# A change to a kernel

A Trainium2 kernel in Tile for eight cores. Each change is traced through the code before it is run; then its result is given, and at the end why.

## The inputs

From the reference program:

~~~python
kernel_name = 'mk_recurrent_d1_jaxref_r4_7fabcd'
_drawn_inputs = setup_float32
def setup_float32(seed: int=0):
    np.random.seed(seed)
    _w = jnp.asarray
    def _L0_attn_setup():
        import jax, jax.numpy as jnp
        import numpy as np
        B, S, D = (4, 512, 256)
        SCALE = 1.0 / np.sqrt(D)
        key = jax.random.key(0)
        k1, k2, k3 = jax.random.split(key, 3)
        x = jax.random.normal(k1, (B, S, D), dtype=jnp.float32)
        bound = 1.0 / np.sqrt(D)
        W_qk = jax.random.uniform(k2, (D, D), minval=-bound, maxval=bound, dtype=jnp.float32)
        W_v = jax.random.uniform(k3, (D, D), minval=-bound, maxval=bound, dtype=jnp.float32)
        alibi_slope = jnp.full((1,), 0.5, dtype=jnp.float32)
        return {'x': x, 'W_qk': W_qk, 'W_v': W_v, 'alibi_slope': alibi_slope}
    _L0_attn_in = _L0_attn_setup()
    def _L0_ffn_setup():
        import math
        import jax, jax.numpy as jnp
        import numpy as np
        B, S, D, F, E = (8, 512, 256, 1024, 8)
        CAPACITY_FACTOR = 1.0
        key = jax.random.key(0)
        k1, k2, k3, k4 = jax.random.split(key, 4)
        x = jax.random.normal(k1, (B, S, D), dtype=jnp.float32)
        Wr = jax.random.normal(k2, (D, E), dtype=jnp.float32) * (1.0 / math.sqrt(D))
        W1 = jax.random.normal(k3, (E, D, F), dtype=jnp.float32) * (1.0 / math.sqrt(D))
        W2 = jax.random.normal(k4, (E, F, D), dtype=jnp.float32) * (1.0 / math.sqrt(F))
        return {'x': x, 'Wr': Wr, 'W1': W1, 'W2': W2}
    _L0_ffn_in = _L0_ffn_setup()
    _d = {'L0_attn_x': _L0_attn_in['x'], 'L0_attn_W_qk': _L0_attn_in['W_qk'], 'L0_attn_W_v': _L0_attn_in['W_v'], 'L0_attn_alibi_slope': _L0_attn_in['alibi_slope'], 'L0_ffn_Wr': _L0_ffn_in['Wr'], 'L0_ffn_W1': _L0_ffn_in['W1'], 'L0_ffn_W2': _L0_ffn_in['W2']}
    _x0 = _d['L0_attn_x']
    _d['L0_attn_x'] = jax.random.normal(jax.random.fold_in(jax.random.key(0), 1), (2, 2048, 256), dtype=_x0.dtype)
    del _x0
    return _d
def setup_float32(seed=0):
    import zlib
    import numpy as np
    out = dict(_drawn_inputs(seed))
    spreads = {}
    factors = {'L0_attn_W_qk': 3.262}
    for name, (base, spread) in spreads.items():
        noise = np.random.default_rng([zlib.crc32(name.encode()), seed]).standard_normal(out[name].shape)
        drawn = base * np.exp(spread * noise) if base else spread * noise
        out[name] = jnp.asarray(drawn.astype(out[name].dtype))
    for name, factor in factors.items():
        out[name] = (out[name] * factor).astype(out[name].dtype)
    return out
def setup_inputs():
    return {k: jnp.asarray(v).astype(jnp.bfloat16) for k, v in setup_float32(0).items()}
~~~

## The kernel

This version passes the check below. Parts that the changes do not touch are left out, as marked.

~~~python
import numpy as np
import concourse.bass as bass
from concourse import mybir
from concourse.libnrt import PhysicalAddress
from concourse.replica_groups import logical_to_physical_core_id, get_dma_mask_from_physical
BF = mybir.dt.bfloat16
F32 = mybir.dt.float32
I32 = mybir.dt.int32
ALU = mybir.AluOpType
ACT = mybir.ActivationFunctionType
AX = mybir.AxisListType
ENG = mybir.EngineType
D = 256
F = 1024
E = 8
CAP = 512
EPS = 1e-5
PHASES = (0, 1, 2, 3)
BANKS = {"b": 3, "t": 2, "m": 2}
DIRECT = (2, 3)
def input_shard_spec():
    ax = ("core_a", "core_b", "hbm")
    return {"L0_ffn_W1": (ax, None, None), "L0_ffn_W2": (ax, None, None)}
def _percore():
    t = np.zeros((8, 8), np.float32)
    for c in range(8):
        t[c, 0] = c - 8
        t[c, 1] = -128 * (c % 4)
        t[c, 2] = c // 4
        t[c, 3:7] = [16 * (c // 4) + 4 * j + c % 4 for j in range(4)]
    return t
class _Plan:
    def __init__(self):
        self.ops, self.writer, self.readers = [], {}, {}
    def __call__(self, engs, fn, r="", w="", dur=0.0, pre=0.0, lat=0.0, ps=None, bias=0.0):
        if isinstance(engs, str):
            engs = {engs: dur}
        r, w = r.split(), w.split()
        i = len(self.ops)
        deps = sorted({p for k in r for p in self.writer[k]})
        self.ops.append(dict(i=i, engs=engs, fn=fn, deps=deps, pre=pre, lat=lat, ps=ps, bias=bias, r=r, w=w))
        for k in r:
            self.readers.setdefault(k, []).append(i)
        for k in w:
            self.writer.setdefault(k, []).append(i)
            if k in ("rxq", "stq"):
                self.writer[k] = [i]
        return i
    def order(self, free, bufs, look=0.08, xlat=0.17, slat=None):
        ops = self.ops
        slat = slat or {}
        n = len(ops)
        succ = [[] for _ in ops]
        for o in ops:
            for d in o["deps"]:
                succ[d].append(o["i"])
        prio = [0.0] * n
        for i in range(n - 1, -1, -1):
            o = ops[i]
            m = min(o["engs"].values())
            prio[i] = m + o["lat"] + o["bias"] + max([prio[s] + ops[s]["pre"] + 0.12 for s in succ[i]] + [0.0])
        end, eng, start = {}, {}, {}
        free = dict(free)
        slots = {t: [0.0] * b for t, b in bufs.items()}
        held = {t: [] for t in bufs}
        todo = set(range(n))
        out = []
        while todo:
            cands = []
            for i in todo:
                o = ops[i]
                if any(d not in end for d in o["deps"]):
                    continue
                slot = 0.0
                if o["ps"]:
                    tag, name = o["ps"]
                    q = held[tag]
                    if len(q) >= bufs[tag]:
                        rs = self.readers.get(q[-bufs[tag]], [])
                        if any(x not in end for x in rs):
                            continue
                        slot = max([end[x] for x in rs]) + xlat
                best = None
                for e, d in o["engs"].items():
                    t = max(free.get(e, 0.0), slot)
                    for p in o["deps"]:
                        t = max(t, end[p] + ops[p]["lat"] + o["pre"] + (xlat if eng[p] != e else slat.get(e, 0.1)))
                    if best is None or t + d < best[0] + best[2]:
                        best = (t, e, d)
                cands.append((best[0], -prio[i], i, best))
            if not cands:
                raise RuntimeError("no operation can start")
            t0 = min(c[0] for c in cands)
            _, _, i, (t, e, d) = min((c for c in cands if c[0] <= t0 + look), key=lambda c: (c[1], c[0]))
            start[i], end[i], eng[i] = t, t + d, e
            free[e] = t + d
            if ops[i]["ps"]:
                held[ops[i]["ps"][0]].append(ops[i]["ps"][1])
            todo.discard(i)
            out.append(i)
        out.sort(key=lambda i: (start[i], i))
        return [(ops[i], eng[i], start[i], end[i]) for i in out]
def kernel(tc, ins, outs):
    nc = tc.nc
    x, out = ins["L0_attn_x"], outs[0]
    xf = x[:, :, :].rearrange("b s d -> (b s) d")
    of = out[:, :, :].rearrange("b s d -> (b s) d")
    pid = nc.sync.partition_id()
    pcore = nc.inline_tensor(_percore(), name="pcore_tab")
    with (
        tc.sbuf_pool(name="sb", bufs=1) as sb,
        tc.tile_pool(name="dr", bufs=1, space=bass.MemoryType.DRAM) as dr,
# ... lines 113 to 116 left out
    ):
        V, S, G, T = nc.vector, nc.scalar, nc.gpsimd, nc.tensor
        eng_of = {"v": V, "s": S, "g": G, "t": T}
        tiles = {}
        def new(name, shape, dtype=F32):
            tiles[name] = sb.tile(shape, dtype, name=name)
            return tiles[name]
        def bank(tag, name, shape, dtype=F32):
            tiles[name] = {"b": pb, "t": pt, "m": pm}[tag].tile(shape, dtype, name=name, tag=tag)
            return tiles[name]
        st_own, em_own = new("st_own", [128, 8]), new("em_own", [128, 4])
        st_all, em_all = new("st_all", [128, 8, 8]), new("em_all", [128, 8, 4])
        fin = [new(f"fin{j}", [128, 8, D], BF) for j in range(4)]
        gbuf = dr.tile([4, 8, 128, D], BF, name="gbuf")
        def iota(t, pattern, mul):
            G.iota(t[:], pattern=pattern, base=0, channel_multiplier=mul, allow_small_or_imprecise_dtypes=True)
        pmi = new("pmi", [128, 128])
        iota(pmi, [[1, 128]], -1)
        iota8 = new("iota8", [128, 8])
# ... lines 136 to 140 left out
        ) as cc:
            sem_e, sem_g, sem_f, sem_s = cc.sems[0], cc.sems[1:5], cc.sems[5:10], cc.sems[10]
            with tc.manual_schedule(engines={ENG.PE, ENG.Activation, ENG.DVE, ENG.Pool}):
# ... lines 144 to 152 left out
                for h in range(2):
                    nc.sync.dma_start(out=xo[h][:], in_=xv[bass.ds(bsel, 1), bass.ds(ksel, 1), :, 2 * h:2 * h + 2].rearrange("b k p j d -> (b k p) j d"))
                pc = new("pc", [128, 8])
                nc.sync.dma_start(out=pc[:], in_=pcore[bass.ds(pid, 1), :].broadcast_to([128, 8]))
                xb = [new(f"xb{c}", [128, 4, D], BF) for c in range(4)]
                xbs = xf[bass.ds(bsel * 2048, 2048), :].rearrange("(c t p) d -> c p t d", t=4, p=128)
                wqk = new("wqk", [128, 2, D], BF)
                w1 = [new(f"w1_{h}", [128, 2, 512], BF) for h in range(2)]
                w1s = ins["L0_ffn_W1"][0, :, :].rearrange("(a p) (h f) -> h p a f", p=128, h=2)
                for h in range(2):
                    nc.sync.dma_start(out=w1[h][:], in_=w1s[h])
                nc.sync.dma_start(out=wqk[:], in_=ins["L0_attn_W_qk"][:, :].rearrange("(a p) e -> p a e", p=128))
                nc.sync.dma_start(out=xb[0][:], in_=xbs[0])
                w2 = new("w2", [128, 8, D], BF)
                wv = new("wv", [128, 2, D], BF)
                warm = new("warm", [128, 512], BF)
                V.memset(warm[:], 0.0)
                wact = new("wact", [128, 2])
                V.memset(wact[:], 1.0)
                S.activation(out=wact[:, 0:1], in_=wact[:, 0:1], func=ACT.Sqrt)
                wp = pw.tile([128, 512], F32, name="wp")
                def keep_clock(n):
                    for _ in range(n):
                        T.matmul(wp[:], lhsT=warm[:, 0:128], rhs=warm[:], start=True, stop=True)
# ... lines 177 to 211 left out
                def centered(dst_ps, w, blk):
                    for a in range(2):
                        T.matmul(dst_ps, lhsT=(cent if a == blk else negj)[:], rhs=w[:, a, :], start=(a == 0), stop=(a == 1))
# ... lines 215 to 225 left out
                sloff = new("sloff", [128, 4])
                V.tensor_scalar(out=sloff[:], in0=offs[:], scalar1=slope[:], scalar2=None, op0=ALU.mult)
                op = _Plan()
                def released(key, at):
                    op("x" + key, None, w=key, dur=0.0, pre=0.0, lat=at)
                for k, at in (("xo0", 3.65), ("xo1", 4.05), ("pc", 4.25), ("w1_0", 5.05), ("w1_1", 5.85), ("wqk", 6.25), ("xb0", 7.05)):
                    released(k, at)
                def affine(e, out_, in_, scale, bias_):
                    if e == "s":
                        S.activation(out=out_, in_=in_, func=ACT.Identity, scale=scale, bias=bias_)
                    else:
                        eng_of[e].tensor_scalar(out=out_, in0=in_, scalar1=scale, scalar2=bias_, op0=ALU.mult, op1=ALU.add)
                def copy(e, out_, in_):
                    if e == "s":
                        S.copy(out_, in_)
                    else:
                        eng_of[e].tensor_copy(out_, in_)
                def evac(src, dst, r, w, shape_view, engs):
                    op(engs, lambda e: copy(e, shape_view(dst), tiles[src][:]), r=r, w=w)
                def transposes(name, src, n, r):
                    def fn(e):
                        ps = bank("t", name, [128, n, 128], BF)
                        for t in range(n):
                            T.transpose(ps[:, t, :], src(t), ident[:])
                    op("t", fn, r=r, w=name, dur=(0.107 if name.startswith("xops") else 0.066) * n, ps=("t", name))
                EV = {"v": 0.33, "s": 0.48}
                xoT = [new(f"xoT{h}", [128, 2, 2, 128], BF) for h in range(2)]
                mvo = new("mvo", [128, 4, 2])
                def stats(t):
                    st = new(f"st{t}", [128, 6])
                    def a(e):
                        V.bn_stats(out=st[:], in_=xown[t])
                    def b(e):
                        V.bn_aggr(out=mvo[:, t, :], in_=st[:])
                    op("v", a, r=f"xo{t // 2}", w=f"st{t}", dur=0.34)
                    op("v", b, r=f"st{t}", w="mvo", dur=0.07)
                for h in range(2):
                    transposes(f"xops{h}", lambda i, h=h: xo[h][:, i % 2, (i // 2) * 128:(i // 2 + 1) * 128], 4, f"xo{h}")
                    op({"s": 0.48}, lambda e, h=h: copy(e, xoT[h][:].rearrange("p a t q -> p (a t) q"), tiles[f"xops{h}"][:]), r=f"xops{h}", w=f"xoT{h}")
                for t in range(4):
                    stats(t)
                def logits(e):
                    lg = bank("m", "lg", [128, 4, E])
                    for j in range(4):
                        for i in range(4):
                            T.matmul(lg[:, j, :], lhsT=xoT[j // 2][:, i // 2, j % 2, :], rhs=(wrh, wrl)[i % 2][:, i // 2, :], start=(i == 0), stop=(i == 3))
                op("t", logits, r="xoT0 xoT1", w="lg", dur=0.52, ps=("m", "lg"))
                rso, nbo = st_own[:, 0:4], st_own[:, 4:8]
                std = new("std", [128, 4])
                op("s", lambda e: S.activation(out=std[:], in_=mvo[:, :, 1], func=ACT.Sqrt, bias=epsb[:]), r="mvo", w="std", dur=0.19)
                op("s", lambda e: S.activation(out=wact[:, 1:2], in_=wact[:, 1:2], func=ACT.Exp), r="std", w="exptab", dur=1.37)
                op("v", lambda e: V.reciprocal(out=rso, in_=std[:]), r="std", w="rso", dur=0.09)
                op("v", lambda e: V.scalar_tensor_tensor(out=nbo, in0=mvo[:, :, 0], scalar=-1.0, in1=rso, op0=ALU.mult, op1=ALU.mult), r="rso mvo", w="nbo", dur=0.07)
                lmx = new("lmx", [128, 4])
                cand = new("cand", [128, 4, E])
                op("v", lambda e: V.tensor_reduce(out=lmx[:], in_=tiles["lg"][:], axis=AX.X, op=ALU.max), r="lg", w="lmx", dur=0.1)
                for j in range(4):
                    op("v", lambda e, j=j: V.scalar_tensor_tensor(out=cand[:, j, :], in0=tiles["lg"][:, j, :], scalar=lmx[:, j:j + 1], in1=iota8[:], op0=ALU.is_equal, op1=ALU.mult), r="lg lmx", w="cand", dur=0.07)
                state = {}
                def argmax(e):
                    state["em"] = V.tensor_reduce(out=em_own[:], in_=cand[:], axis=AX.X, op=ALU.min)
                op("v", argmax, r="cand", w="em", dur=0.1)
                def share(e, all_, own, sem):
                    inc = cc.remote_dma_broadcast_einops(all_[:], own[:], remote_sem=sem, repeat="R p f -> S p R f")
                    cc.wait_inc(sem, inc, acquire=[all_[:]])
                def share_experts(e):
                    share(e, em_all, em_own, sem_e)
                    def after(dma):
                        tc.add_manual_dep(dma.ins, state["em"].ins.name, mybir.DependencyInfo(mybir.DependencyClass.Sync, mybir.DependencyReason.DATA), reason="load behind the exchange")
                    for c in range(1, 4):
                        after(nc.sync.dma_start(out=xb[c][:], in_=xbs[c]))
                    after(nc.sync.dma_start(out=w2[:], in_=ins["L0_ffn_W2"][0, :, :].rearrange("(a p) d -> p a d", p=128)))
                    after(nc.sync.dma_start(out=wv[:], in_=ins["L0_attn_W_v"][:, :].rearrange("(a p) e -> p a e", p=128)))
                op("g", lambda e: share(e, st_all, st_own, sem_s), r="nbo rso", w="sents", dur=0.05)
                op("d", None, r="sents", w="exs", pre=0.25, dur=0.14, lat=0.25)
                op("g", share_experts, r="em sents", w="sent", dur=0.05)
                op("d", None, r="sent", w="ex", pre=0.25, dur=0.14, lat=0.25)
                prev = "ex"
                for k, t in (("xb1", 0.8), ("xb2", 0.8), ("xb3", 0.8), ("w2", 1.6), ("wv", 0.4)):
                    op("d", None, r="sent " + prev, w=k, pre=0.8 if prev == "ex" else -0.7, dur=t, lat=0.75)
                    prev = k
                bias = [new(f"bias{o}", [128, 512]) for o in range(4)]
                for o in range(4):
                    op({"s": 0.71, "v": 0.46, "g": 0.75}, lambda e, o=o: affine(e, bias[o][:], rel[:], slope[:], sloff[:, o:o + 1]), r="em" if o else "", w=f"bias{o}" if o else "braw")
                npc = new("npc", [128, 1])
                pen = new("pen", [128, 512])
# ... lines 312 to 319 left out
                def first_slot(e):
                    T.matmul(bank("b", "bps", [32, 1])[:], lhsT=sc[:, 0:32], rhs=ones[:], start=True, stop=True)
                def column_table(e):
                    ct = bank("b", "ct", [32, 129])
                    T.matmul(ct[:, 128:129], lhsT=m33[:, 0:32], rhs=ones[:], start=True, stop=True)
                    T.matmul(ct[:, 0:128], lhsT=dm[:], rhs=tri[:], start=True, stop=True)
                op("t", first_slot, r="sc", w="bps", dur=0.04, ps=("b", "bps"))
                op("t", column_table, r="m dm", w="ct", dur=0.12, ps=("b", "ct"))
                bnd = new("bnd", [32, 1])
                op("v", lambda e: V.tensor_copy(bnd[:], tiles["bps"][:]), r="bps", w="bnd", dur=0.07)
                op("s", lambda e: S.copy(tab[:, 0:129], tiles["ct"][:]), r="ct", w="tab", dur=0.16)
                ge = [new(f"ge{h}", [32, w_], BF) for h, w_ in ((0, 128), (1, 384))]
                for h, sl, d in ((0, slice(0, 128), 0.14), (1, slice(128, 512), 0.31)):
                    op("v", lambda e, h=h, sl=sl: V.tensor_scalar(out=ge[h][:], in0=iotas[:, sl], scalar1=bnd[:, 0:1], scalar2=None, op0=ALU.is_ge), r="bnd", w=f"ge{h}", dur=d)
                dv = {}
                def slots_0(e):
                    dps = bank("b", "dps0", [128, 1, 130])
                    T.matmul(dps[:, 0, :], lhsT=ge[0][:], rhs=tab[:], start=True, stop=True)
                def slots_1(e):
                    dps = bank("b", "dps1", [128, 3, 130])
                    for t in range(3):
                        T.matmul(dps[:, t, :], lhsT=ge[1][:, t * 128:(t + 1) * 128], rhs=tab[:], start=True, stop=True)
# ... lines 342 to 361 left out
                NO = {"v": 0.26, "s": 0.49, "g": 0.53}
# ... lines 363 to 370 left out
                def query(a):
                    def fn(e):
                        ps = bank("b", f"qps{a}", [128, 512])
                        for kk in range(2):
                            T.matmul(ps[:], lhsT=wqk[:, kk, a * 128:(a + 1) * 128], rhs=xnoT[kk][:].rearrange("p t q -> p (t q)"), start=(kk == 0), stop=(kk == 1))
                    return fn
                for a in range(2):
                    op("t", query(a), r="xnoT0 xnoT1 wqk", w=f"qps{a}", dur=0.5, ps=("b", f"qps{a}"))
                    op({"s": 0.48, "v": 0.6}, lambda e, a=a: S.mul(qT[a][:], tiles[f"qps{a}"][:], 1.0 / 16.0) if e == "s" else V.tensor_scalar(out=qT[a][:], in0=tiles[f"qps{a}"][:], scalar1=1.0 / 16.0, scalar2=None, op0=ALU.mult), r=f"qps{a}", w=f"qT{a}")
                lsh = [new(f"lsh{i}", [128, 4, E]) for i in range(3)]
                hp = new("hp", [128, 4])
                hsum, hinv = new("hsum", [128, 4]), new("hinv", [128, 4])
                op("v", lambda e: V.tensor_tensor(out=lsh[0][:], in0=tiles["lg"][:], in1=lmx[:].unsqueeze(2).broadcast_to([128, 4, E]), op=ALU.subtract), r="lg lmx", w="lsh0", dur=0.1)
                op("v", lambda e: V.tensor_tensor(out=lsh[1][:], in0=lsh[0][:], in1=rso.unsqueeze(2).broadcast_to([128, 4, E]), op=ALU.mult), r="lsh0 rso", w="lsh1", dur=0.1)
                op("s", lambda e: S.activation(out=lsh[2][:], in_=lsh[1][:], func=ACT.Exp), r="lsh1 exptab", w="lsh2", dur=0.12)
                op("v", lambda e: V.tensor_reduce(out=hsum[:], in_=lsh[2][:], axis=AX.X, op=ALU.add), r="lsh2", w="hsum", dur=0.1)
                op("v", lambda e: V.reciprocal(out=hinv[:], in_=hsum[:]), r="hsum", w="hinv", dur=0.09)
                op("v", lambda e: V.scalar_tensor_tensor(out=hp[:], in0=hinv[:], scalar=0.5, in1=rso, op0=ALU.mult, op1=ALU.mult), r="hinv rso", w="hp", dur=0.07)
                s2 = st_all[:].rearrange("p (b k) s -> p b k s", b=2)
                sdf, sst = new("sdf", [128, 4, 8]), new("sst", [128, 4, 8])
# ... lines 391 to 401 left out
                wvT = new("wvT", [128, 2, D], BF)
                transposes("wvps", lambda i: wv[:, i % 2, (i // 2) * 128:(i // 2 + 1) * 128], 4, "wv")
                op(EV, lambda e: copy(e, wvT[:].rearrange("p a (b q) -> p (a b) q", b=2), tiles["wvps"][:]), r="wvps", w="wvT")
                emf, oh, oho = new("emf", [128, 32]), new("oh", [128, E, 32], BF), new("oho", [128, 4, E], BF)
                op({"v": 0.09}, lambda e: V.tensor_copy(emf[:].rearrange("p (b j k) -> p b j k", b=2, j=4), em_v), r="ex", w="emf")
                op({"v": 0.34}, lambda e: V.tensor_tensor(out=oh[:], in0=emf[:].unsqueeze(1).broadcast_to([128, E, 32]), in1=iota8[:].unsqueeze(2).broadcast_to([128, E, 32]), op=ALU.is_equal), r="emf", w="oh")
                op({"v": 0.1}, lambda e: V.tensor_tensor(out=oho[:], in0=em_own[:].unsqueeze(2).broadcast_to([128, 4, E]), in1=iota8[:].unsqueeze(1).broadcast_to([128, 4, E]), op=ALU.is_equal), r="em", w="oho")
                before, e128 = new("before", [32, 4]), new("e128", [128, 4])
                op({"v": 0.07}, lambda e: V.tensor_scalar(out=before[:], in0=pc[0:32, 3:7], scalar1=iota32[:], scalar2=None, op0=ALU.is_gt), r="pc em", w="before")
                op({"v": 0.07}, lambda e: V.tensor_scalar(out=e128[:], in0=em_own[:], scalar1=128.0, scalar2=1024.0, op0=ALU.mult, op1=ALU.add), r="em", w="e128")
                def column_counts(e):
                    cps = bank("m", "cps", [32, E])
                    for q in range(E):
                        T.matmul(cps[:, q:q + 1], lhsT=oh[:, q, :], rhs=ones[:], start=True, stop=True)
# ... lines 416 to 418 left out
                def ranks(e):
                    rk = bank("m", "rk", [128, 4, E])
                    flat = rk[:].rearrange("p j e -> p (j e)")
                    T.matmul(flat, lhsT=strict[:], rhs=oho[:].rearrange("p j e -> p (j e)"), start=True, stop=False)
                    T.matmul(flat, lhsT=ones32[0:32, :], rhs=ccol[:].rearrange("p j e -> p (j e)"), start=False, stop=True)
# ... lines 424 to 438 left out
                def up(t, h):
                    def fn(e):
                        ps = bank("b", f"hps{t}{h}", [128, 4, 128])
                        for fb in range(4):
                            for a in range(2):
                                T.matmul(ps[:, fb, :], lhsT=w1c[h][:, a, fb * 128:(fb + 1) * 128], rhs=xeT[t][:, a, :], start=(a == 0), stop=(a == 1))
                    return fn
                def relu(t, h):
                    def fn(e):
                        if e == "s":
                            S.activation(out=hT[t][h][:], in_=tiles[f"hps{t}{h}"][:], func=ACT.Relu)
                        else:
                            V.tensor_scalar(out=hT[t][h][:], in0=tiles[f"hps{t}{h}"][:], scalar1=0.0, scalar2=None, op0=ALU.max)
                    return fn
                def down(t):
                    def fn(e):
                        ps = bank("m", f"yps{t}", [128, D])
                        for fb in range(8):
                            T.matmul(ps[:], lhsT=hT[t][fb // 4][:, fb % 4, :], rhs=w2[:, fb, :], start=(fb == 0), stop=(fb == 7))
                    return fn
                def send(t):
                    def fn(e):
                        inc = cc.remote_dma_broadcast_einops(gbuf[t], gs[t][:], remote_sem=sem_g[t], repeat="R p f -> S R p f")
                        state[f"sent{t}"] = inc
                    return fn
# ... lines 464 to 473 left out
                def attend_out(j):
                    def project(e):
                        oT = state[f"oT{j}"]
                        ps = bank("m", f"spo{j}", [128, D])
                        for a in range(2):
                            T.matmul(ps[:], lhsT=oT[:, a, :], rhs=wvT[:, a, :], start=(a == 0), stop=(a == 1))
                    op("t", project, r=f"oT{j} wvT" + (f" gg{j}" if j in DIRECT else ""), w=f"spo{j}", dur=0.27, ps=("m", f"spo{j}"))
                sn = [new(f"sn{j}", [128, D], BF) for j in range(4)]
                for j in range(4):
# ... lines 483 to 488 left out
                    def score(c, j=j):
                        def fn(e):
                            ps = bank("b", f"sps{j}{c}", [128, 512])
                            for a in range(2):
                                T.matmul(ps[:], lhsT=qT[a][:, j * 128:(j + 1) * 128], rhs=xnT[c][a][:].rearrange("p t q -> p (t q)"), start=(a == 0), stop=(a == 1))
                        return fn
                    for c in range(nch):
                        op("t", score(c), r=f"qT0 qT1 xnT{c}", w=f"sps{j}{c}", dur=0.52, ps=("b", f"sps{j}{c}"))
                        op("v", lambda e, c=c, j=j, sbf=sbf, mx=mx: V.tensor_tensor_reduce(out=sbf[:, c, :], in0=tiles[f"sps{j}{c}"][:], in1=bias[j - c][:], scale=1.0, scalar=-3.0e38, op0=ALU.add, op1=ALU.max, accum_out=mx[:, c:c + 1]), r=f"sps{j}{c} bias{j - c}", w=f"sbf{j}", dur=0.61)
                    op("v", lambda e, mx=mx, nmx=nmx: V.tensor_reduce(out=nmx[:], in_=mx[:], axis=AX.X, op=ALU.max, negate=True), r=f"sbf{j}", w=f"nmx{j}", dur=0.07)
                    op("s", lambda e, p=p, sbf=sbf, nmx=nmx, l=l: S.activation(out=p[:].rearrange("p a b -> p (a b)"), in_=sbf[:].rearrange("p a b -> p (a b)"), func=ACT.Exp, bias=nmx[:], accum_out=l[:]), r=f"sbf{j} nmx{j} exptab", w=f"p{j}", dur=0.29 + 0.425 * nch)
                    op("v", lambda e, rl=rl, l=l: V.reciprocal(out=rl[:], in_=l[:]), r=f"p{j}", w=f"rl{j}", dur=0.07)
                    op("v", lambda e, rl=rl, rlh=rlh, j=j: V.tensor_tensor(out=rlh[:], in0=rl[:], in1=hp[:, j:j + 1], op=ALU.mult), r=f"rl{j} hp", w=f"rlh{j}", dur=0.07)
                    for c in range(nch):
                        nm = f"pps{j}{c}"
                        transposes(nm, lambda b, p=p, c=c: p[:, 4 * c + b, :], 4, f"p{j}")
                        op(EV, lambda e, pT=pT, c=c, nm=nm: copy(e, pT[:, 4 * c:4 * c + 4, :], tiles[nm][:]), r=nm, w=f"pT{j}")
                    def values(a, j=j, nch=nch, pT=pT):
                        def fn(e):
                            ps = bank("m", f"ops{j}", [128, 2, 128]) if a == 0 else tiles[f"ops{j}"]
                            for kb in range(4 * nch):
                                T.matmul(ps[:, a, :], lhsT=xn[kb // 4][:, kb % 4, a * 128:(a + 1) * 128], rhs=pT[:, kb, :], start=(kb == 0), stop=(kb == 4 * nch - 1))
                        return fn
# ... lines 512 to 515 left out
                    state[f"oT{j}"] = oT
                    state[f"rlh{j}"] = rlh
                    if j not in DIRECT:
                        attend_out(j)
                        op({"s": 0.36, "v": 0.39}, lambda e, j=j, rlh=rlh: S.activation(out=sn[j][:], in_=tiles[f"spo{j}"][:], func=ACT.Copy, scale=rlh[:]) if e == "s" else V.tensor_scalar(out=sn[j][:], in0=tiles[f"spo{j}"][:], scalar1=rlh[:], scalar2=None, op0=ALU.mult), r=f"spo{j} rlh{j}", w=f"sn{j}")
                op.writer["rxq"] = op.writer["stq"] = []
                gflat = gbuf[:].rearrange("t r p d -> (t r p) d")
                def gather(j):
                    def fn(e):
                        if j == PHASES[0]:
                            for t in range(4):
                                cc.wait_inc(sem_g[t], state[f"sent{t}"], acquire=[gbuf[t]])
                        G.indirect_dma_start(out=gt[j][:], out_offset=None, in_=gflat, in_offset=bass.IndirectOffsetOnAxis(ap=cidx[:, j:j + 1], axis=0), oob_is_err=False)
                    return fn
                for i, j in enumerate(PHASES):
                    op("g", gather(j), r="gr0 gr1 gr2 gr3 cidx" + (f" gtq{PHASES[i - 1]}" if i else ""), w=f"gtq{j}", dur=0.96)
                    op("d", None, r=f"gtq{j}", w=f"gt{j}", pre=0.5, dur=0.19, lat=0.75)
                    thn, pr, pr2 = (new(f"{nm}{j}", [128, D], BF) for nm in ("thn", "pr", "prs"))
                    op("s", lambda e, j=j, thn=thn: S.activation(out=thn[:], in_=gt[j][:], func=ACT.Tanh, scale=hp[:, j:j + 1]), r=f"gt{j} hp exptab", w=f"thn{j}", dur=0.4)
                    if j in DIRECT:
                        op("v", lambda e, j=j, thn=thn, pr=pr: V.scalar_tensor_tensor(out=pr[:], in0=thn[:], scalar=1.0, in1=gt[j][:], op0=ALU.add, op1=ALU.mult), r=f"thn{j} gt{j}", w=f"gg{j}", dur=0.34)
                        attend_out(j)
                        op("v", lambda e, j=j, pr=pr, pr2=pr2: V.scalar_tensor_tensor(out=pr2[:], in0=tiles[f"spo{j}"][:], scalar=state[f"rlh{j}"][:], in1=pr[:], op0=ALU.mult, op1=ALU.mult), r=f"spo{j} rlh{j} gg{j}", w=f"prs{j}", dur=0.4)
                    else:
                        op("v", lambda e, j=j, pr=pr: V.tensor_tensor(out=pr[:], in0=sn[j][:], in1=gt[j][:], op=ALU.mult), r=f"sn{j} gt{j}", w=f"pr{j}", dur=0.2)
# ... lines 541 to 543 left out
                    for q in range(2):
                        op("rx", None, r=f"snd{j} rxq", w=f"rxq rx{j}{q}", dur=0.6)
                        op(f"u{j}{q}", None, r=f"rx{j}{q}", w=f"iss{j}{q}", dur=0.7)
                        op("store", None, r=f"iss{j}{q} stq", w=f"stq st{j}{q}", dur=0.63)
                        op(f"e{j}{q}", None, r=f"st{j}{q}", w=f"end{j}{q}", dur=1.3)
                plan = op.order({"t": 4.0, "v": 3.6, "s": 3.6, "g": 3.1, "d": 6.0}, BANKS, slat={"t": 0.0})
                last = 4.0
                for o, e, t0, t1 in plan:
                    if e == "t":
                        gap = t0 - last
                        if t0 < 13.0 and gap > 0.45:
                            keep_clock(int((gap - 0.1) / 0.3))
                        last = t1
                    if o["fn"]:
                        o["fn"](e)
            ov = of.rearrange("(b j k p) d -> j b p k d", b=2, j=4, k=4)
            def pieces(j):
                if j != PHASES[-1]:
                    return [(sem_f[j], slice(0, 128))]
                return [(sem_f[j], slice(0, 64)), (sem_f[4], slice(64, 128))]
            for arm in tc.SwitchCoreId([ENG.Pool, ENG.SP]):
# ... lines 565 to 584 left out
~~~

## The check

Each version is built for the chip and then run in the instruction-level simulator with its race detector on. The run must end, and the outputs must be finite and agree with the reference within bounds. A version can fail by a data race, a semaphore race, a deadlock, NaN or inf, wrong values, a read of memory that it has not written, or a refusal by the build. The simulator fills memory that was never written with NaN and refuses most reads of bytes that still belong to an earlier tile. Tile gives a tile its slot at its first write; tiles of one tag take their slots in the order in which the code first writes them, while other ready work may be reordered; a deadlock over slots is found when the kernel is built. The race detector takes semaphore waits and drains, with what follows from them, as order. Queue order serves between TensorE's matmuls and transposes, except in the row-tile case below; on another engine it does not order a compute instruction's write after an earlier compute instruction's read, whatever the distance. It also counts as data races, when nothing orders them, two engines on one PSUM bank and 32-partition quadrant, reads included; two matmuls from different row tiles of one tiling mode into one bank and quadrant; and two Pool instructions in which different Q7 cores both read or both write the same 16 partitions, the cores being counted from each operand's start partition. A wait on an engine's compute instruction covers its earlier compute instructions. Most reads of SBUF or PSUM bytes last written under another tensor's name are refused, padding included.

## Change 1, to the kernel above

~~~diff
--- before.py
+++ after.py
@@ -16,8 +16,8 @@
 CAP = 512
 EPS = 1e-5
 PHASES = (0, 1, 2, 3)
-BANKS = {"b": 3, "t": 2, "m": 2}
-DIRECT = (2, 3)
+BANKS = {'b': 2, 't': 3, 'm': 2}
+DIRECT = (3,)
 def input_shard_spec():
     ax = ("core_a", "core_b", "hbm")
     return {"L0_ffn_W1": (ax, None, None), "L0_ffn_W2": (ax, None, None)}
@@ -29,6 +29,17 @@
         t[c, 2] = c // 4
         t[c, 3:7] = [16 * (c // 4) + 4 * j + c % 4 for j in range(4)]
     return t
+ORDER = """
+38g 11v 7t 13v 42g 9t 15v 8s 17v 10v 12v 14v 16v k2 19t 18v 20s 21s 23v 24v 25v 26v k1 74t 27v 22v 28v 83v 29g 84s 31g 76t 82g 85v 43v 75s 138g 39v
+86t 77s 40g 78t 45v 87s 100v 46v 80t 47v 136g 101v 79s 44v 41g 88t 81s 48t 89v 102g 103s 50v 137v k1 49t 90t 104g 52v 51s 53v 105s 54t 141t 91v 134t
+112g 113s 106t 56v 139v 55t 58v 135s 110g 107v 108t 111s 59v 118g 57v 109v 92t 119s 62v 60g 66v 114t 93s 63v 116t 70v 67v 71v 117s 115v 120g 192t 142v
+129s 121v 64g 94v 222t 193v 126s 122t 127s 223v 124t 128g 152t 123s 207t 68g 153v 125v 154t 194v 208v 195s 143t 72g 130t 155v 162t 156t 131s 163v 205t
+144v 140v 157s 145v 95v 146v 148v 198t 149v 96s 206v 172t 266s 164t 173v 166t 199v 165v 182t 158t 167s 183v 147v 150v 209v 151v 196v 97v 210s 184t 98v
+159v 99v 174t 160g 185v 168t 175s 197v 211v 212v 176t 169s 186t 170g 177s 132t 187s 178t 133v 188t 179s 180g 226t 189s 224t 190g 227v 213t 225v 215t
+214s 245t 216v 247t 228v 246v 229s 200t 201t 248v 243t 267g 202v 249t 244v 203t 250v 217t 204s 232t 230v 251v 231v 234t 252s 233v 236t 235v 218t 282g
+237v 270v 238t 219v 297g 220t 269s 253v 255t 254v 221s 257t 271v 312g 259t 256v 258s 239t 285v 284s 272v 260v 261t 240s 286v 299s 262v 241t 287v 263t
+242s 300v 314s 301v 264t 315v 302v 265s 316t 317v 318v
+"""
 class _Plan:
     def __init__(self):
         self.ops, self.writer, self.readers = [], {}, {}
@@ -46,60 +57,6 @@
             if k in ("rxq", "stq"):
                 self.writer[k] = [i]
         return i
-    def order(self, free, bufs, look=0.08, xlat=0.17, slat=None):
-        ops = self.ops
-        slat = slat or {}
-        n = len(ops)
-        succ = [[] for _ in ops]
-        for o in ops:
-            for d in o["deps"]:
-                succ[d].append(o["i"])
-        prio = [0.0] * n
-        for i in range(n - 1, -1, -1):
-            o = ops[i]
-            m = min(o["engs"].values())
-            prio[i] = m + o["lat"] + o["bias"] + max([prio[s] + ops[s]["pre"] + 0.12 for s in succ[i]] + [0.0])
-        end, eng, start = {}, {}, {}
-        free = dict(free)
-        slots = {t: [0.0] * b for t, b in bufs.items()}
-        held = {t: [] for t in bufs}
-        todo = set(range(n))
-        out = []
-        while todo:
-            cands = []
-            for i in todo:
-                o = ops[i]
-                if any(d not in end for d in o["deps"]):
-                    continue
-                slot = 0.0
-                if o["ps"]:
-                    tag, name = o["ps"]
-                    q = held[tag]
-                    if len(q) >= bufs[tag]:
-                        rs = self.readers.get(q[-bufs[tag]], [])
-                        if any(x not in end for x in rs):
-                            continue
-                        slot = max([end[x] for x in rs]) + xlat
-                best = None
-                for e, d in o["engs"].items():
-                    t = max(free.get(e, 0.0), slot)
-                    for p in o["deps"]:
-                        t = max(t, end[p] + ops[p]["lat"] + o["pre"] + (xlat if eng[p] != e else slat.get(e, 0.1)))
-                    if best is None or t + d < best[0] + best[2]:
-                        best = (t, e, d)
-                cands.append((best[0], -prio[i], i, best))
-            if not cands:
-                raise RuntimeError("no operation can start")
-            t0 = min(c[0] for c in cands)
-            _, _, i, (t, e, d) = min((c for c in cands if c[0] <= t0 + look), key=lambda c: (c[1], c[0]))
-            start[i], end[i], eng[i] = t, t + d, e
-            free[e] = t + d
-            if ops[i]["ps"]:
-                held[ops[i]["ps"][0]].append(ops[i]["ps"][1])
-            todo.discard(i)
-            out.append(i)
-        out.sort(key=lambda i: (start[i], i))
-        return [(ops[i], eng[i], start[i], end[i]) for i in out]
 def kernel(tc, ins, outs):
     nc = tc.nc
     x, out = ins["L0_attn_x"], outs[0]
@@ -157,19 +114,19 @@
                 xb = [new(f"xb{c}", [128, 4, D], BF) for c in range(4)]
                 xbs = xf[bass.ds(bsel * 2048, 2048), :].rearrange("(c t p) d -> c p t d", t=4, p=128)
                 wqk = new("wqk", [128, 2, D], BF)
+                nc.sync.dma_start(out=wqk[:], in_=ins["L0_attn_W_qk"][:, :].rearrange("(a p) e -> p a e", p=128))
+                nc.sync.dma_start(out=xb[0][:], in_=xbs[0])
                 w1 = [new(f"w1_{h}", [128, 2, 512], BF) for h in range(2)]
                 w1s = ins["L0_ffn_W1"][0, :, :].rearrange("(a p) (h f) -> h p a f", p=128, h=2)
                 for h in range(2):
                     nc.sync.dma_start(out=w1[h][:], in_=w1s[h])
-                nc.sync.dma_start(out=wqk[:], in_=ins["L0_attn_W_qk"][:, :].rearrange("(a p) e -> p a e", p=128))
-                nc.sync.dma_start(out=xb[0][:], in_=xbs[0])
                 w2 = new("w2", [128, 8, D], BF)
                 wv = new("wv", [128, 2, D], BF)
                 warm = new("warm", [128, 512], BF)
                 V.memset(warm[:], 0.0)
                 wact = new("wact", [128, 2])
                 V.memset(wact[:], 1.0)
-                S.activation(out=wact[:, 0:1], in_=wact[:, 0:1], func=ACT.Sqrt)
+                S.activation(out=wact[:, 0:1], in_=wact[:, 0:1], func=ACT.Ln)
                 wp = pw.tile([128, 512], F32, name="wp")
                 def keep_clock(n):
                     for _ in range(n):
@@ -228,7 +185,7 @@
                 op = _Plan()
                 def released(key, at):
                     op("x" + key, None, w=key, dur=0.0, pre=0.0, lat=at)
-                for k, at in (("xo0", 3.65), ("xo1", 4.05), ("pc", 4.25), ("w1_0", 5.05), ("w1_1", 5.85), ("wqk", 6.25), ("xb0", 7.05)):
+                for k, at in (("xo0", 3.65), ("xo1", 4.05), ("pc", 4.25), ("wqk", 5.05), ("xb0", 5.8), ("w1_0", 6.6), ("w1_1", 7.4)):
                     released(k, at)
                 def affine(e, out_, in_, scale, bias_):
                     if e == "s":
@@ -261,7 +218,7 @@
                     op("v", b, r=f"st{t}", w="mvo", dur=0.07)
                 for h in range(2):
                     transposes(f"xops{h}", lambda i, h=h: xo[h][:, i % 2, (i // 2) * 128:(i // 2 + 1) * 128], 4, f"xo{h}")
-                    op({"s": 0.48}, lambda e, h=h: copy(e, xoT[h][:].rearrange("p a t q -> p (a t) q"), tiles[f"xops{h}"][:]), r=f"xops{h}", w=f"xoT{h}")
+                    op({"s": 0.48, "v": 0.33}, lambda e, h=h: copy(e, xoT[h][:].rearrange("p a t q -> p (a t) q"), tiles[f"xops{h}"][:]), r=f"xops{h}", w=f"xoT{h}")
                 for t in range(4):
                     stats(t)
                 def logits(e):
@@ -271,10 +228,9 @@
                             T.matmul(lg[:, j, :], lhsT=xoT[j // 2][:, i // 2, j % 2, :], rhs=(wrh, wrl)[i % 2][:, i // 2, :], start=(i == 0), stop=(i == 3))
                 op("t", logits, r="xoT0 xoT1", w="lg", dur=0.52, ps=("m", "lg"))
                 rso, nbo = st_own[:, 0:4], st_own[:, 4:8]
-                std = new("std", [128, 4])
-                op("s", lambda e: S.activation(out=std[:], in_=mvo[:, :, 1], func=ACT.Sqrt, bias=epsb[:]), r="mvo", w="std", dur=0.19)
-                op("s", lambda e: S.activation(out=wact[:, 1:2], in_=wact[:, 1:2], func=ACT.Exp), r="std", w="exptab", dur=1.37)
-                op("v", lambda e: V.reciprocal(out=rso, in_=std[:]), r="std", w="rso", dur=0.09)
+                lnv = new("lnv", [128, 4])
+                op("s", lambda e: S.activation(out=lnv[:], in_=mvo[:, :, 1], func=ACT.Ln, bias=epsb[:]), r="mvo", w="lnv", dur=0.19)
+                op("s", lambda e: S.activation(out=rso, in_=lnv[:], func=ACT.Exp, scale=-0.5), r="lnv", w="rso", dur=0.19)
                 op("v", lambda e: V.scalar_tensor_tensor(out=nbo, in0=mvo[:, :, 0], scalar=-1.0, in1=rso, op0=ALU.mult, op1=ALU.mult), r="rso mvo", w="nbo", dur=0.07)
                 lmx = new("lmx", [128, 4])
                 cand = new("cand", [128, 4, E])
@@ -292,16 +248,16 @@
                     share(e, em_all, em_own, sem_e)
                     def after(dma):
                         tc.add_manual_dep(dma.ins, state["em"].ins.name, mybir.DependencyInfo(mybir.DependencyClass.Sync, mybir.DependencyReason.DATA), reason="load behind the exchange")
+                    after(nc.sync.dma_start(out=wv[:], in_=ins["L0_attn_W_v"][:, :].rearrange("(a p) e -> p a e", p=128)))
                     for c in range(1, 4):
                         after(nc.sync.dma_start(out=xb[c][:], in_=xbs[c]))
                     after(nc.sync.dma_start(out=w2[:], in_=ins["L0_ffn_W2"][0, :, :].rearrange("(a p) d -> p a d", p=128)))
-                    after(nc.sync.dma_start(out=wv[:], in_=ins["L0_attn_W_v"][:, :].rearrange("(a p) e -> p a e", p=128)))
                 op("g", lambda e: share(e, st_all, st_own, sem_s), r="nbo rso", w="sents", dur=0.05)
                 op("d", None, r="sents", w="exs", pre=0.25, dur=0.14, lat=0.25)
                 op("g", share_experts, r="em sents", w="sent", dur=0.05)
                 op("d", None, r="sent", w="ex", pre=0.25, dur=0.14, lat=0.25)
                 prev = "ex"
-                for k, t in (("xb1", 0.8), ("xb2", 0.8), ("xb3", 0.8), ("w2", 1.6), ("wv", 0.4)):
+                for k, t in (("wv", 0.4), ("xb1", 0.8), ("xb2", 0.8), ("xb3", 0.8), ("w2", 1.6)):
                     op("d", None, r="sent " + prev, w=k, pre=0.8 if prev == "ex" else -0.7, dur=t, lat=0.75)
                     prev = k
                 bias = [new(f"bias{o}", [128, 512]) for o in range(4)]
@@ -327,7 +283,7 @@
                 op("t", column_table, r="m dm", w="ct", dur=0.12, ps=("b", "ct"))
                 bnd = new("bnd", [32, 1])
                 op("v", lambda e: V.tensor_copy(bnd[:], tiles["bps"][:]), r="bps", w="bnd", dur=0.07)
-                op("s", lambda e: S.copy(tab[:, 0:129], tiles["ct"][:]), r="ct", w="tab", dur=0.16)
+                op({"s": 0.16, "v": 0.14}, lambda e: copy(e, tab[:, 0:129], tiles["ct"][:]), r="ct", w="tab")
                 ge = [new(f"ge{h}", [32, w_], BF) for h, w_ in ((0, 128), (1, 384))]
                 for h, sl, d in ((0, slice(0, 128), 0.14), (1, slice(128, 512), 0.31)):
                     op("v", lambda e, h=h, sl=sl: V.tensor_scalar(out=ge[h][:], in0=iotas[:, sl], scalar1=bnd[:, 0:1], scalar2=None, op0=ALU.is_ge), r="bnd", w=f"ge{h}", dur=d)
@@ -382,7 +338,7 @@
                 hsum, hinv = new("hsum", [128, 4]), new("hinv", [128, 4])
                 op("v", lambda e: V.tensor_tensor(out=lsh[0][:], in0=tiles["lg"][:], in1=lmx[:].unsqueeze(2).broadcast_to([128, 4, E]), op=ALU.subtract), r="lg lmx", w="lsh0", dur=0.1)
                 op("v", lambda e: V.tensor_tensor(out=lsh[1][:], in0=lsh[0][:], in1=rso.unsqueeze(2).broadcast_to([128, 4, E]), op=ALU.mult), r="lsh0 rso", w="lsh1", dur=0.1)
-                op("s", lambda e: S.activation(out=lsh[2][:], in_=lsh[1][:], func=ACT.Exp), r="lsh1 exptab", w="lsh2", dur=0.12)
+                op("s", lambda e: S.activation(out=lsh[2][:], in_=lsh[1][:], func=ACT.Exp), r="lsh1", w="lsh2", dur=0.12)
                 op("v", lambda e: V.tensor_reduce(out=hsum[:], in_=lsh[2][:], axis=AX.X, op=ALU.add), r="lsh2", w="hsum", dur=0.1)
                 op("v", lambda e: V.reciprocal(out=hinv[:], in_=hsum[:]), r="hsum", w="hinv", dur=0.09)
                 op("v", lambda e: V.scalar_tensor_tensor(out=hp[:], in0=hinv[:], scalar=0.5, in1=rso, op0=ALU.mult, op1=ALU.mult), r="hinv rso", w="hp", dur=0.07)
@@ -403,9 +359,9 @@
                 transposes("wvps", lambda i: wv[:, i % 2, (i // 2) * 128:(i // 2 + 1) * 128], 4, "wv")
                 op(EV, lambda e: copy(e, wvT[:].rearrange("p a (b q) -> p (a b) q", b=2), tiles["wvps"][:]), r="wvps", w="wvT")
                 emf, oh, oho = new("emf", [128, 32]), new("oh", [128, E, 32], BF), new("oho", [128, 4, E], BF)
-                op({"v": 0.09}, lambda e: V.tensor_copy(emf[:].rearrange("p (b j k) -> p b j k", b=2, j=4), em_v), r="ex", w="emf")
-                op({"v": 0.34}, lambda e: V.tensor_tensor(out=oh[:], in0=emf[:].unsqueeze(1).broadcast_to([128, E, 32]), in1=iota8[:].unsqueeze(2).broadcast_to([128, E, 32]), op=ALU.is_equal), r="emf", w="oh")
-                op({"v": 0.1}, lambda e: V.tensor_tensor(out=oho[:], in0=em_own[:].unsqueeze(2).broadcast_to([128, 4, E]), in1=iota8[:].unsqueeze(1).broadcast_to([128, 4, E]), op=ALU.is_equal), r="em", w="oho")
+                op({"v": 0.09, "g": 0.25}, lambda e: eng_of[e].tensor_copy(emf[:].rearrange("p (b j k) -> p b j k", b=2, j=4), em_v), r="ex", w="emf")
+                op({"v": 0.34, "g": 0.7}, lambda e: eng_of[e].tensor_tensor(out=oh[:], in0=emf[:].unsqueeze(1).broadcast_to([128, E, 32]), in1=iota8[:].unsqueeze(2).broadcast_to([128, E, 32]), op=ALU.is_equal), r="emf", w="oh")
+                op({"v": 0.1, "g": 0.25}, lambda e: eng_of[e].tensor_tensor(out=oho[:], in0=em_own[:].unsqueeze(2).broadcast_to([128, 4, E]), in1=iota8[:].unsqueeze(1).broadcast_to([128, 4, E]), op=ALU.is_equal), r="em", w="oho")
                 before, e128 = new("before", [32, 4]), new("e128", [128, 4])
                 op({"v": 0.07}, lambda e: V.tensor_scalar(out=before[:], in0=pc[0:32, 3:7], scalar1=iota32[:], scalar2=None, op0=ALU.is_gt), r="pc em", w="before")
                 op({"v": 0.07}, lambda e: V.tensor_scalar(out=e128[:], in0=em_own[:], scalar1=128.0, scalar2=1024.0, op0=ALU.mult, op1=ALU.add), r="em", w="e128")
@@ -496,7 +452,7 @@
                         op("t", score(c), r=f"qT0 qT1 xnT{c}", w=f"sps{j}{c}", dur=0.52, ps=("b", f"sps{j}{c}"))
                         op("v", lambda e, c=c, j=j, sbf=sbf, mx=mx: V.tensor_tensor_reduce(out=sbf[:, c, :], in0=tiles[f"sps{j}{c}"][:], in1=bias[j - c][:], scale=1.0, scalar=-3.0e38, op0=ALU.add, op1=ALU.max, accum_out=mx[:, c:c + 1]), r=f"sps{j}{c} bias{j - c}", w=f"sbf{j}", dur=0.61)
                     op("v", lambda e, mx=mx, nmx=nmx: V.tensor_reduce(out=nmx[:], in_=mx[:], axis=AX.X, op=ALU.max, negate=True), r=f"sbf{j}", w=f"nmx{j}", dur=0.07)
-                    op("s", lambda e, p=p, sbf=sbf, nmx=nmx, l=l: S.activation(out=p[:].rearrange("p a b -> p (a b)"), in_=sbf[:].rearrange("p a b -> p (a b)"), func=ACT.Exp, bias=nmx[:], accum_out=l[:]), r=f"sbf{j} nmx{j} exptab", w=f"p{j}", dur=0.29 + 0.425 * nch)
+                    op("s", lambda e, p=p, sbf=sbf, nmx=nmx, l=l: S.activation(out=p[:].rearrange("p a b -> p (a b)"), in_=sbf[:].rearrange("p a b -> p (a b)"), func=ACT.Exp, bias=nmx[:], accum_out=l[:]), r=f"sbf{j} nmx{j}", w=f"p{j}", dur=0.29 + 0.425 * nch)
                     op("v", lambda e, rl=rl, l=l: V.reciprocal(out=rl[:], in_=l[:]), r=f"p{j}", w=f"rl{j}", dur=0.07)
                     op("v", lambda e, rl=rl, rlh=rlh, j=j: V.tensor_tensor(out=rlh[:], in0=rl[:], in1=hp[:, j:j + 1], op=ALU.mult), r=f"rl{j} hp", w=f"rlh{j}", dur=0.07)
                     for c in range(nch):
@@ -518,6 +474,7 @@
                     if j not in DIRECT:
                         attend_out(j)
                         op({"s": 0.36, "v": 0.39}, lambda e, j=j, rlh=rlh: S.activation(out=sn[j][:], in_=tiles[f"spo{j}"][:], func=ACT.Copy, scale=rlh[:]) if e == "s" else V.tensor_scalar(out=sn[j][:], in0=tiles[f"spo{j}"][:], scalar1=rlh[:], scalar2=None, op0=ALU.mult), r=f"spo{j} rlh{j}", w=f"sn{j}")
+                op("s", lambda e: S.activation(out=wact[:, 1:2], in_=wact[:, 1:2], func=ACT.Tanh), r="xe0 lsh2", w="tanhtab", dur=1.37)
                 op.writer["rxq"] = op.writer["stq"] = []
                 gflat = gbuf[:].rearrange("t r p d -> (t r p) d")
                 def gather(j):
@@ -531,7 +488,7 @@
                     op("g", gather(j), r="gr0 gr1 gr2 gr3 cidx" + (f" gtq{PHASES[i - 1]}" if i else ""), w=f"gtq{j}", dur=0.96)
                     op("d", None, r=f"gtq{j}", w=f"gt{j}", pre=0.5, dur=0.19, lat=0.75)
                     thn, pr, pr2 = (new(f"{nm}{j}", [128, D], BF) for nm in ("thn", "pr", "prs"))
-                    op("s", lambda e, j=j, thn=thn: S.activation(out=thn[:], in_=gt[j][:], func=ACT.Tanh, scale=hp[:, j:j + 1]), r=f"gt{j} hp exptab", w=f"thn{j}", dur=0.4)
+                    op("s", lambda e, j=j, thn=thn: S.activation(out=thn[:], in_=gt[j][:], func=ACT.Tanh, scale=hp[:, j:j + 1]), r=f"gt{j} hp tanhtab", w=f"thn{j}", dur=0.4)
                     if j in DIRECT:
                         op("v", lambda e, j=j, thn=thn, pr=pr: V.scalar_tensor_tensor(out=pr[:], in0=thn[:], scalar=1.0, in1=gt[j][:], op0=ALU.add, op1=ALU.mult), r=f"thn{j} gt{j}", w=f"gg{j}", dur=0.34)
                         attend_out(j)
@@ -546,16 +503,12 @@
                         op(f"u{j}{q}", None, r=f"rx{j}{q}", w=f"iss{j}{q}", dur=0.7)
                         op("store", None, r=f"iss{j}{q} stq", w=f"stq st{j}{q}", dur=0.63)
                         op(f"e{j}{q}", None, r=f"st{j}{q}", w=f"end{j}{q}", dur=1.3)
-                plan = op.order({"t": 4.0, "v": 3.6, "s": 3.6, "g": 3.1, "d": 6.0}, BANKS, slat={"t": 0.0})
-                last = 4.0
-                for o, e, t0, t1 in plan:
-                    if e == "t":
-                        gap = t0 - last
-                        if t0 < 13.0 and gap > 0.45:
-                            keep_clock(int((gap - 0.1) / 0.3))
-                        last = t1
-                    if o["fn"]:
-                        o["fn"](e)
+                for tok in ORDER.split():
+                    if tok[0] == "k":
+                        keep_clock(int(tok[1:]))
+                        continue
+                    o = op.ops[int(tok[:-1])]
+                    o["fn"](tok[-1])
             ov = of.rearrange("(b j k p) d -> j b p k d", b=2, j=4, k=4)
             def pieces(j):
                 if j != PHASES[-1]:
~~~

### Trace

1. The hunks, in order.
   - `BANKS` becomes b 2, t 3, m 2, and `DIRECT` becomes `(3,)`, so j=2 takes the `sn` path.
   - `order()` is replaced by the fixed list `ORDER`.
   - `wqk` and `xb[0]` are loaded before `w1`, and the `released` estimates follow.
   - The warm-up activation becomes Ln.
   - The `xoT` copy may run on VectorE.
   - `std`, `exptab` and the reciprocal become `lnv` (Ln) and `rso` (Exp, scale -0.5) on ScalarE.
   - The `wv` load moves ahead of `xb1`.
   - The `tab` copy may run on either engine.
   - `emf`, `oh` and `oho` may run on GpSimd.
   - `exptab` leaves the read lists, and a Tanh warm-up `tanhtab` is added on `wact[:, 1:2]`.
   - The replay loop runs `op.ops[int(tok[:-1])]`.

2. Space. The pools hold 2+3+2 banks, and `wp` in `pw` takes one more: 8 banks of 2 KiB, the whole of PSUM. A tile `[128, 512]` F32 is one bank, and `[128, 3, 130]` F32 is 1560 bytes. SBUF only swaps one small tile for another.

3. Do the numbers in `ORDER` name the intended ops?
   - 0-6 are `released`; 7/8 and 9/10 transpose and copy `xo`; 11-18 are stats; 19 logits, 20 `lnv`, 21 `rso`, 22 `nbo`.
   - 23-28 lead to argmax. 29 and 31 are shares, 38-41 bias.
   - 48 and 49 are `first_slot` and `column_table`, 50 `bnd`, 51 `tab`, 52/53 `ge`, 54/55 slots.
   - 90-93 are the queries, 94-99 run from `lsh0` to `hp`, 134/135 `wvT`, 136-140 from `emf` to `e128`, 141 counts, 143 `ranks`.
   - 192 starts j=0, 205 j=1, 222 j=2, 243 j=3. Op 266 is `tanhtab`. Gathers are 267, 282, 297 and 312.

   The engine letters agree: 267g, 282g, 297g and 312g are gathers, and 316t is the one deferred `project`. The absent numbers (30, 32-37, 61, 65, 161, 268 and the like) fit fn-less ops. Ops 273, 288 and 303 come from lines left out, so their lack of a function can only be inferred from the spacing.

4. Can tag b, now two slots, deadlock? As a sufficient test, a tile needs the readers of the tile two before it ahead of it in the list. The PE order after the `w1c` work is 48, 49, 90, 54, 55, 92, 192, 222, 207, 154, 156, 205, 164, 166, 184, 174, 176, 186, 226, 224, 245, 247, 243, 249.
   - 90 needs 50v, listed before 49t. 54 needs 51s, which precedes it. 55 needs 91v, which precedes it.
   - 92 needs the readers of `dps0`; 56-59 all stand before it.
   - 192 needs the readers of `dps1`; even 62, 63, 66, 67, 70 and 71 stand before it.
   - 222 needs 93s, 207 needs 193v, 154 needs 223v, 156 needs 208v, 205 needs 155v, 164 needs 157s, 166 needs 206v: all earlier.
   - 184 needs 165v, 174 needs 167s, 176 needs 185v, 186 needs 175s, 226 needs 177s, 224 needs 187s.
   - 245 needs 227v, 247 needs 225v, 243 needs 246v, 249 needs 248v. Each is earlier.

   If 74, 76, 78 and 80 use tag b too, 75s, 77s, 79s and 81s also stand early enough.

5. Tag m, two slots: 19, 141, 143, 158, 168, 178, 188, 200, 203, 217, 238, 220, 241, 263, 316. The late reader of `lg` is 94 (`lsh0`). Does it come after 143? The list has `64g 94v 222t` and only later `195s 143t`, so it does not. 158 needs 142v; 168 needs the `rk` readers, and 144-151 are all listed before it. 178 needs 159v, 188 needs 169s, 200 needs 179s, 203 needs 189s, 217 needs 202v. Ops2 is opened (238t) before 219v reads ops1, which looks risky; its slot comes from `spo0`, read by 204s earlier, and 220t follows 219v. 241 needs 240s, 263 needs 221s, 316 needs 242s. All hold.

6. Tag t, three slots: 7, 9, 86, 88, 134, 106, 108, 114, 116, 122, 124, 152, 130, 162, 198, 172, 182, 132, 213, 215, 232, 234, 236, 255, 257, 259, 261. Tight cases: 114 needs 135s, 130 needs 123s, 172 needs 131s, 132 needs 199v, 232 needs 133v, 261 needs 256v. Each is printed earlier, so the tag is free of cycles.

7. Does any op read before its writer is emitted?
   - `rso`: 20s, 21s, then 22v, then 29g.
   - `em`: 28v, then 31g and 138g. `emf`: 136g, then 137v, then 141t.
   - `hp` 99v precedes 197v, 212v and 269s.
   - `qT`: 91v and 93s precede 192t. `xnT1`: 115v and 117s precede 207t. `xnT3`: 131s and 133v precede 249t.
   - Biases 38-41 precede their scores. `wvT` 135s precedes 203t.
   - Sends 160, 170, 180 and 190 precede 267g, so `state["sent0"]` to `state["sent3"]` exist.
   - `cidx` ends at or before 151v, ahead of 267g. `sn2` 242s precedes 300v, and `sn1` 221s precedes 285v.
   - 144v precedes 140v (`e128`). Whether 144 reads `e128` is in left-out lines; its place directly after `ranks` fits a read of `rk`.

8. GpSimd operands. `emf` reads `em_v`, a view of `em_all`, after the acquire emitted by 31g; `oho` reads `em_own` and `iota8`. All are SBUF, start at partition 0 and span 128 partitions, so each Q7 core stays on its own 16. The Trainium skill bars GpSimd only from PSUM here. The GpSimd engine page warns that Pool order is no barrier between cores; no operand crosses cores. `oh` itself runs as 137v, whose read of `emf` is a cross-engine dependency that Tile tracks.

9. Values. `rso` = exp(-0.5·ln(var+eps)) is the same reciprocal root. Variances are near 1, so Ln is finite; Ln of the memset 1.0 is 0. Exp carries the ulp-level error the skill's ScalarE page reports, far below bf16. The routing argmax reads `lg`, not `rso`. Tanh on `wact[:, 1:2]` reads memset bytes, and no output uses it. Table loads are placed by the compiler as that page states, so the dropped `exptab` ordering carries no value.

10. `DIRECT` for j=2. `attend_out(2)` now runs in the attention loop, `sn[2]` is written by 242s, and `pr` uses `sn[2]` and `gt[2]`. The final factor for the other branch is in left-out lines that j=0 and j=1 already use, with nothing in them tied to j=2 that the printed lines show.

11. Moved loads: only queue order changes, and each consumer waits on its tile's DMA. `wv` keeps its `after(...)` edge to argmax, which precedes it. Both shares stay ordered 29g, 31g on every core, so the semaphore counts are unchanged.

12. Weighing. The riskiest new access is the first write of a two-slot b or m tile; 238t ahead of 219v is the sharpest, closed by 204s having read `spo0`. Remaining doubt lies in unseen op bodies and in whether GpSimd accepts `is_equal`. The forecast is a pass.

Verdict before the run: it passes the check (chance of passing: 82 in 100).

### Result

The version was refused by the build.

~~~text
AssertionError: tensor_tensor on nc.gpsimd: is_equal with in0 dt.float32, in1 dt.float32 and out dt.bfloat16 has no Pool-engine datapath: with a floating-point out the Pool engine runs only pow, or add, subtract and mult on floating-point inputs (neuron-cc: NCC_IBIR766 "the Pool engine only supports pow/add/subtract/mult for float TensorTensor", or NCC_IXCG966 / NCC_IXCG083 when in0 is a 32- or 64-bit integer); use nc.vector.tensor_tensor
~~~

## Trying a fix

The message names a GpSimd `tensor_tensor` with `is_equal`, `in0` and `in1` float32 and out bfloat16. In the emitted order, `138g` is that instruction: 134 and 135 are `wvT`, 136 `emf`, 137 `oh` and 138 `oho`. It compares `em_own` with `iota8` and writes the BF tile `oho`. The change added "g" to its engines and put `138g` into `ORDER`, so `eng_of[e]` became GpSimd. Step 12 raised this only as a doubt. As a `tensor_tensor` with a BF output the comparison needs VectorE, and `ranks` takes `oho` as a BF operand. `28v` has already written `em_own` there, so the token can stay in place as `138v`. Op 137 carries the same unsupported option, though `ORDER` runs it as `137v`; that option goes too. `136g` is a plain copy, outside the message, and stays.

~~~diff
--- before.py
+++ after.py
@@ -31,5 +31,5 @@
     return t
 ORDER = """
-38g 11v 7t 13v 42g 9t 15v 8s 17v 10v 12v 14v 16v k2 19t 18v 20s 21s 23v 24v 25v 26v k1 74t 27v 22v 28v 83v 29g 84s 31g 76t 82g 85v 43v 75s 138g 39v
+38g 11v 7t 13v 42g 9t 15v 8s 17v 10v 12v 14v 16v k2 19t 18v 20s 21s 23v 24v 25v 26v k1 74t 27v 22v 28v 83v 29g 84s 31g 76t 82g 85v 43v 75s 138v 39v
 86t 77s 40g 78t 45v 87s 100v 46v 80t 47v 136g 101v 79s 44v 41g 88t 81s 48t 89v 102g 103s 50v 137v k1 49t 90t 104g 52v 51s 53v 105s 54t 141t 91v 134t
 112g 113s 106t 56v 139v 55t 58v 135s 110g 107v 108t 111s 59v 118g 57v 109v 92t 119s 62v 60g 66v 114t 93s 63v 116t 70v 67v 71v 117s 115v 120g 192t 142v
@@ -361,6 +361,6 @@
                 emf, oh, oho = new("emf", [128, 32]), new("oh", [128, E, 32], BF), new("oho", [128, 4, E], BF)
                 op({"v": 0.09, "g": 0.25}, lambda e: eng_of[e].tensor_copy(emf[:].rearrange("p (b j k) -> p b j k", b=2, j=4), em_v), r="ex", w="emf")
-                op({"v": 0.34, "g": 0.7}, lambda e: eng_of[e].tensor_tensor(out=oh[:], in0=emf[:].unsqueeze(1).broadcast_to([128, E, 32]), in1=iota8[:].unsqueeze(2).broadcast_to([128, E, 32]), op=ALU.is_equal), r="emf", w="oh")
-                op({"v": 0.1, "g": 0.25}, lambda e: eng_of[e].tensor_tensor(out=oho[:], in0=em_own[:].unsqueeze(2).broadcast_to([128, 4, E]), in1=iota8[:].unsqueeze(1).broadcast_to([128, 4, E]), op=ALU.is_equal), r="em", w="oho")
+                op({"v": 0.34}, lambda e: V.tensor_tensor(out=oh[:], in0=emf[:].unsqueeze(1).broadcast_to([128, E, 32]), in1=iota8[:].unsqueeze(2).broadcast_to([128, E, 32]), op=ALU.is_equal), r="emf", w="oh")
+                op({"v": 0.1}, lambda e: V.tensor_tensor(out=oho[:], in0=em_own[:].unsqueeze(2).broadcast_to([128, 4, E]), in1=iota8[:].unsqueeze(1).broadcast_to([128, 4, E]), op=ALU.is_equal), r="em", w="oho")
                 before, e128 = new("before", [32, 4]), new("e128", [128, 4])
                 op({"v": 0.07}, lambda e: V.tensor_scalar(out=before[:], in0=pc[0:32, 3:7], scalar1=iota32[:], scalar2=None, op0=ALU.is_gt), r="pc em", w="before")
~~~

Both float comparisons now run on VectorE, as they did before the change, so this refusal cannot recur from 137 or 138. The move needs no PSUM slot, alters no operation number and keeps `oho` ahead of `143t`. `138v` waits only for `em_own` and `iota8`, both written earlier. The build stopped early in the list, so a later refusal or a fault in the fixed order could still be hidden. The slot orders of tags b, m and t read sound, which favours a pass. Chance of passing: 86 in 100.

The patched version passed the check.

The pass confirms that the Pool comparison was the only fault the check met, and that the list holds with `138v`; the patched version was not run on a chip. The patch cures the fault. It gives up running `oho` on GpSimd and the unused option for `oh`. Both calls now name `V`, so the letter of their tokens no longer picks an engine. No run tested the `oh` edit alone. The absolute number 138 for `oho` depends on operations in left-out lines and on their spacing; since both calls now name `V`, the pass does not by itself show which token called `oho`.

## Why change 1 failed

The deciding rule comes from the build's message: in a `tensor_tensor` with a floating-point output, Pool runs only pow, or add, subtract and mult on floating-point inputs. Before the change both calls named `V`, whatever engine letter the replay passed in. `eng_of[e]` removed that protection, and the replay line `o["fn"](tok[-1])` let the token decide.

On a chip. The build refuses this version, so no program exists and nothing reaches a chip.

The trace in hindsight. Step 8 went wrong. It took up `oho` on GpSimd and rested on "All are SBUF, start at partition 0 and span 128 partitions" and "The Trainium skill bars GpSimd only from PSUM here". Memory and partitions were tested; the operator with its types was not. The remark on the order of the Q7 cores beside it was sound but did not bear on this.

Step 12 then named the doubt, "whether GpSimd accepts `is_equal`", without pursuing it, and still forecast a pass.

The printed code showed the call in full, though not Pool's rule. What stayed unchecked was the builder's operator list for Pool.

The slot counts in steps 4 to 6 did not decide the refusal. The patched version keeps that order apart from the engine of token 138, and it passed.

To carry over. When a change lets an elementwise `tensor_tensor` move from VectorE to GpSimd, check the operator together with input and output types against what Pool can run; a comparison such as `is_equal` with a floating-point output is refused. With a fixed schedule, read the engine letter of each token to see which calls really move.
